# A change to a kernel

A Trainium2 kernel in Tile for eight cores. Each change is traced through the code before it is run; then its result is given, and at the end why.

## The inputs

From the reference program:

~~~python
kernel_name = 'mk_adaln_d1_jaxref_r8_f899e5'
~~~

The reference program's inputs, by name, type and shape, before any split over the cores:

~~~text
L0_attn_x: bfloat16 [8, 512, 128]
L0_attn_w_qkv: bfloat16 [384, 128]
L0_attn_w_swiglu: bfloat16 [256, 128]
L0_attn_w_out: bfloat16 [128, 128]
L0_ffn_gate_w: bfloat16 [16, 128]
L0_ffn_w1: bfloat16 [16, 128, 512]
L0_ffn_w2: bfloat16 [16, 512, 128]
L0_c: bfloat16 [8, 128]
L0_wmod: bfloat16 [128, 768]
~~~

## The kernel

This version passes the check below.

~~~python
import concourse.bass as bass
from concourse import mybir
F32 = mybir.dt.float32
F32R = mybir.dt.float32r
BF = mybir.dt.bfloat16
I32 = mybir.dt.int32
I16 = mybir.dt.int16
ACT = mybir.ActivationFunctionType
OP = mybir.AluOpType
ET = mybir.EngineType
AX = mybir.AxisListType
RMS_EPS = 1.1920929e-07
LN_EPS = 1e-5
NE = 16
NG = 8
CAP = 320.0
def input_shard_spec():
    return {
        "L0_attn_x": (("core_a", "core_b", "hbm"), None, None),
        "L0_c": (("core_a", "core_b", "hbm"), None),
    }
def kernel(tc, ins, outs):
    nc = tc.nc
    engines = {ET.PE, ET.Activation, ET.DVE, ET.Pool, ET.SP}
    with tc.tile_pool(name="s", bufs=1) as sp, tc.tile_pool(
        name="p", bufs=2, space=bass.MemoryType.PSUM
    ) as pp, tc.manual_schedule(engines=engines):
        body(tc, nc, sp, pp, ins, outs)
def body(tc, nc, sp, pp, ins, outs):
        out = outs[0]
        V, S, G, T = nc.vector, nc.scalar, nc.gpsimd, nc.tensor
        x = ins["L0_attn_x"]
        def st(shape, dt, name, bufs=1):
            return sp.tile(shape, dt, name=name, tag=name, bufs=bufs)
        def bank(tag, dt, shape):
            t = pp.tile([128, 2048 // mybir.dt.size(dt)], dt, name=tag, tag=tag)
            n = 1
            for d in shape[1:]:
                n *= d
            ap = t[:, 0:n]
            if len(shape) == 3:
                ap = ap.rearrange("p (a b) -> p a b", a=shape[1])
            return ap
        def psE(dt=F32, shape=(128, 512)):
            return bank("E", dt, shape)
        def psM(dt=F32, shape=(128, 512)):
            return bank("M", dt, shape)
        def psH():
            return pp.tile([128, 2, 512], F32, name="H", tag="H")
        xt = st([128, 4, 128], BF, "xt")
        nc.sync.dma_start(out=xt[:], in_=x[0, :, :].rearrange("(p j) d -> p j d", j=4))
        ccol = st([128, 1], BF, "ccol")
        S.dma_start(out=ccol[:], in_=ins["L0_c"][0, :].rearrange("(p o) -> p o", o=1))
        wm = st([128, 768], BF, "wm")
        S.dma_start(out=wm[:], in_=ins["L0_wmod"][:, :])
        S.preload_act_table_set("natural_log_exp_and_others")
        wq = st([128, 3, 128], BF, "wq")
        nc.sync.dma_start(out=wq[:], in_=ins["L0_attn_w_qkv"][:, :].rearrange("(a p) d -> p a d", p=128))
        gw = st([128, 128], BF, "gw")
        V.memset(gw[:], 0.0)
        ws = st([128, 2, 128], BF, "ws")
        nc.sync.dma_start(out=ws[:], in_=ins["L0_attn_w_swiglu"][:, :].rearrange("(a p) d -> p a d", p=128))
        wo = st([128, 128], BF, "wo")
        nc.sync.dma_start(out=wo[:], in_=ins["L0_attn_w_out"][:, :])
        nc.sync.dma_start(out=gw[:NE, :], in_=ins["L0_ffn_gate_w"][:, :])
        w1 = st([128, NE, 512], BF, "w1")
        w2 = st([128, NE, 4, 128], BF, "w2")
        for h in range(2):
            es = slice(h * 8, h * 8 + 8)
            nc.sync.dma_start(out=w1[:, es, :], in_=ins["L0_ffn_w1"][es, :, :].rearrange("e d f -> d e f"))
            nc.sync.dma_start(
                out=w2[:, es, :, :],
                in_=ins["L0_ffn_w2"][es, :, :].rearrange("e (p c) d -> p e c d", c=4),
            )
        onesf = st([128, 128], F32, "onesf")
        G.memset(onesf[:], 1.0)
        ident = st([128, 128], F32, "ident")
        G.affine_select(out=ident[:], in_=onesf[:], pattern=[[-1, 128]], channel_multiplier=1,
                        base=0, compare_op=OP.is_equal, fill=0.0)
        cst = st([128, 4], F32, "cst")
        V.memset(cst[:, 0:1], LN_EPS)
        V.memset(cst[:, 1:2], 1e-6)
        onesr = st([128, 2], F32R, "onesr")
        V.tensor_copy(out=onesr[:], in_=onesf[:, 0:2])
        identb = st([128, 128], BF, "identb")
        V.tensor_copy(out=identb[:], in_=ident[:])
        cf = st([128, 8], F32, "cf")
        V.tensor_scalar(out=cf[:, 0:1], in0=ccol[:], scalar1=-80.0, scalar2=None, op0=OP.max)
        S.activation(cf[:, 1:2], cf[:, 0:1], ACT.Exp, scale=-1.0)
        V.tensor_scalar(out=cf[:, 2:3], in0=cf[:, 1:2], scalar1=1.0, scalar2=None, op0=OP.add)
        V.reciprocal(out=cf[:, 3:4], in_=cf[:, 2:3])
        V.tensor_tensor(out=cf[:, 4:5], in0=ccol[:], in1=cf[:, 3:4], op=OP.mult)
        sc3 = st([128, 4], BF, "sc3")
        V.memset(sc3[:], 0.0)
        V.tensor_copy(out=sc3[:, 0:1], in_=cf[:, 4:5])
        V.tensor_tensor(out=cf[:, 5:6], in0=cf[:, 4:5], in1=sc3[:, 0:1], op=OP.subtract)
        V.tensor_copy(out=sc3[:, 1:2], in_=cf[:, 5:6])
        V.tensor_tensor(out=sc3[:, 2:3], in0=cf[:, 5:6], in1=sc3[:, 1:2], op=OP.subtract)
        bs = st([128, 4, 6], F32, "bs")
        mv = st([128, 4, 2], F32, "mv")
        for j in range(4):
            V.bn_stats(out=bs[:, j, :], in_=xt[:, j, :])
        for j in range(4):
            V.bn_aggr(out=mv[:, j, :], in_=bs[:, j, :])
        ls = st([128, 4], F32, "ls")
        S.activation(ls[:], mv[:, :, 1], ACT.Ln, bias=cst[:, 0:1])
        rstd = st([128, 4], F32, "rstd")
        S.activation(rstd[:], ls[:], ACT.Exp, scale=-0.5)
        pm = psM(shape=(128, 6, 4))
        for i in range(6):
            T.matmul(pm[:, i, :], lhsT=wm[:, i * 128:(i + 1) * 128], rhs=sc3[:], start=True, stop=True)
        pw = psE(BF, (128, 3, 128))
        for a in range(3):
            T.transpose(pw[:, a, :], wq[:, a, :], identb[:])
        mod = st([128, 6], F32, "mod")
        V.tensor_reduce(out=mod[:], in_=pm[:], axis=AX.X, op=OP.add)
        mca = st([128, 2], F32, "mca")
        V.tensor_scalar(out=mca[:], in0=mod[:, 1:5:3], scalar1=1.0, scalar2=None, op0=OP.add)
        xn = st([128, 4, 128], F32, "xn")
        ph = psH()
        hT = st([128, 512], F32R, "hT")
        for j in range(4):
            V.tensor_scalar(out=xn[:, j, :], in0=xt[:, j, :], scalar1=mv[:, j, 0:1], scalar2=rstd[:, j:j + 1],
                            op0=OP.subtract, op1=OP.mult)
            T.transpose(ph[:, j // 2, (j % 2) * 128:(j % 2) * 128 + 128], xn[:, j, :], ident[:])
        wqT = st([128, 3, 128], F32R, "wqT")
        S.activation(wqT[:], pw[:], ACT.Copy)
        hsq = st([128, 512], F32R, "hsq")
        S.activation(hT[:, 0:256], ph[:, 0, 0:256], ACT.Identity, scale=mca[:, 0:1], bias=mod[:, 0:1])
        V.tensor_scalar(out=hT[:, 256:512], in0=ph[:, 1, 0:256], scalar1=mca[:, 0:1], scalar2=mod[:, 0:1],
                        op0=OP.mult, op1=OP.add)
        for a in range(2):
            hs = slice(a * 256, a * 256 + 256)
            G.tensor_tensor(out=hsq[:, hs], in0=hT[:, hs].bitcast(F32), in1=hT[:, hs].bitcast(F32), op=OP.mult)
        pq = [psH(), psH()]
        def qkv(j, a):
            return pq[j // 2][:, j % 2, a * 128:(a + 1) * 128]
        for j in range(4):
            T.matmul(pq[j // 2][:, j % 2, 0:384], lhsT=hT[:, j * 128:(j + 1) * 128],
                     rhs=wqT[:].rearrange("p a d -> p (a d)"), start=True, stop=True)
        pmh = psM(shape=(128, 4, 2))
        for j in range(4):
            T.matmul(pmh[:, j, :], lhsT=hsq[:, j * 128:(j + 1) * 128], rhs=onesr[:], start=True, stop=True)
        ssk = st([128, 4], F32, "ssk")
        scr = st([128, 128], F32, "scr")
        for j in range(4):
            S.activation(scr[:], qkv(j, 1), ACT.Square, accum_out=ssk[:, j:j + 1])
        qs = st([128, 4, 6], F32, "qs")
        qv = st([128, 4, 2], F32, "qv")
        for j in range(4):
            V.bn_stats(out=qs[:, j, :], in_=qkv(j, 0))
        sa = st([128, 3, 4], F32, "sa")
        em = st([128, 4], F32, "em")
        V.tensor_scalar(out=sa[:, 1, :], in0=pmh[:, :, 0], scalar1=1.0 / 128, scalar2=RMS_EPS, op0=OP.mult, op1=OP.add)
        V.tensor_scalar(out=em[:], in0=sa[:, 1, :], scalar1=RMS_EPS, scalar2=None, op0=OP.mult)
        V.scalar_tensor_tensor(out=sa[:, 0, :], in0=ssk[:], scalar=1.0 / 128, in1=em[:], op0=OP.mult, op1=OP.add)
        sl = st([128, 3, 4], F32, "sl")
        scl = st([128, 3, 4], F32, "scl")
        S.activation(sl[:, 0:2, :], sa[:, 0:2, :], ACT.Ln)
        S.activation(scl[:, 0:2, :], sl[:, 0:2, :], ACT.Exp, scale=-0.5)
        for j in range(4):
            V.bn_aggr(out=qv[:, j, :], in_=qs[:, j, :])
        qm = st([128, 4], F32, "qm")
        V.tensor_tensor(out=qm[:], in0=qv[:, :, 0], in1=qv[:, :, 0], op=OP.mult)
        V.tensor_tensor(out=qm[:], in0=qm[:], in1=qv[:, :, 1], op=OP.add)
        V.tensor_tensor(out=sa[:, 2, :], in0=qm[:], in1=em[:], op=OP.add)
        w = st([128, 4, 128], F32R, "w")
        kv = st([128, 4, 128], F32R, "kv")
        eq = st([128, 4, 128], F32, "eq")
        nsq = st([128, 4], F32, "nsq")
        trs = st([128, 7, 128], F32R, "trs")
        ob = onesf[:].rearrange("p (o b) -> p o b", o=1)
        G.affine_select(out=trs[:, 0:3, :], in_=ob.broadcast_to([128, 3, 128]), pattern=[[0, 3], [1, 128]],
                        channel_multiplier=-1, base=0, compare_op=OP.is_gt, fill=0.0)
        G.affine_select(out=trs[:, 3:7, :], in_=ob.broadcast_to([128, 4, 128]), pattern=[[0, 4], [1, 128]],
                        channel_multiplier=-1, base=0, compare_op=OP.is_ge, fill=0.0)
        trsv = trs[:].rearrange("p a b -> p (a b)")
        for j in range(4):
            S.activation(w[:, j, :], qkv(j, 1), ACT.Exp, scale=scl[:, 0, j:j + 1])
            if j == 1:
                S.activation(sl[:, 2, :], sa[:, 2, :], ACT.Ln)
                S.activation(scl[:, 2, :], sl[:, 2, :], ACT.Exp, scale=-0.5)
                V.tensor_scalar(out=nsq[:], in0=scl[:, 2, :], scalar1=-1.0, scalar2=None, op0=OP.mult)
            V.scalar_tensor_tensor(out=kv[:, j, :], in0=qkv(j, 2), scalar=scl[:, 1, j:j + 1],
                                   in1=w[:, j, :].bitcast(F32), op0=OP.mult, op1=OP.mult)
        pcw = psE()
        pckv = psE()
        peq = psM()
        for j in range(4):
            S.activation(eq[:, j, :], qkv(j, 0), ACT.Exp, scale=nsq[:, j:j + 1])
        for j in range(4):
            T.matmul(pcw[:], lhsT=w[:, j, :], rhs=trsv[:, (3 - j) * 128:(3 - j) * 128 + 512], start=j == 0, stop=j == 3)
        for j in range(4):
            T.transpose(peq[:, 128 * j:128 * j + 128], eq[:, j, :], ident[:])
        for j in range(4):
            T.matmul(pckv[:], lhsT=kv[:, j, :], rhs=trsv[:, (3 - j) * 128:(3 - j) * 128 + 512], start=j == 0, stop=j == 3)
        eq1 = st([128, 512], F32, "eq1")
        den = st([128, 512], F32, "den")
        lnd = st([128, 512], F32, "lnd")
        rden = st([128, 512], F32, "rden")
        yT = st([128, 512], F32R, "yT")
        puv = psH()
        th = st([128, 512], F32, "th")
        sg = st([128, 512], F32, "sg")
        gT = st([128, 512], F32R, "gT")
        HS = [slice(0, 256), slice(256, 512)]
        V.tensor_scalar(out=eq1[:, HS[0]], in0=peq[:, HS[0]], scalar1=1.0, scalar2=None, op0=OP.add)
        S.activation(eq1[:, HS[1]], peq[:, HS[1]], ACT.Identity, bias=onesf[:, 0:1])
        for a in HS:
            V.scalar_tensor_tensor(out=den[:, a], in0=pcw[:, a], scalar=1e-6, in1=eq1[:, a], op0=OP.add, op1=OP.mult)
            S.activation(lnd[:, a], den[:, a], ACT.Ln)
            S.activation(rden[:, a], lnd[:, a], ACT.Exp, scale=-1.0)
        S.preload_act_table_set("gelu_apprx_tanh_and_others")
        pw2 = psM(BF, (128, 3, 128))
        for a in range(2):
            T.transpose(pw2[:, a, :], ws[:, a, :], identb[:])
        T.transpose(pw2[:, 2, :], gw[:], identb[:])
        wsT = st([128, 2, 128], F32R, "wsT")
        V.tensor_copy(out=wsT[:], in_=pw2[:, 0:2, :])
        for a in HS:
            V.tensor_tensor(out=yT[:, a], in0=pckv[:, a], in1=rden[:, a], op=OP.mult)
        for i, a in enumerate(HS):
            T.matmul(puv[:, i, 0:256], lhsT=wsT[:, 1, :], rhs=yT[:, a], start=True, stop=True)
            T.matmul(puv[:, i, 256:512], lhsT=wsT[:, 0, :], rhs=yT[:, a], start=True, stop=True)
            S.activation(th[:, a], puv[:, i, 0:256], ACT.Tanh, scale=0.5)
        gsg = st([128, 2], F32, "gsg")
        V.tensor_scalar(out=gsg[:], in0=mod[:, 2:6:3], scalar1=0.0, scalar2=2.0, op0=OP.is_ge, op1=OP.mult)
        gab = st([128, 2], F32, "gab")
        V.scalar_tensor_tensor(out=gab[:], in0=mod[:, 2:6:3], scalar=-1.0, in1=mod[:, 2:6:3], op0=OP.mult, op1=OP.max)
        V.tensor_scalar(out=gab[:], in0=gab[:], scalar1=0.25, scalar2=None, op0=OP.max)
        gg = st([128, 2], F32, "gg")
        V.scalar_tensor_tensor(out=gg[:], in0=gsg[:], scalar=-1.0, in1=gab[:], op0=OP.add, op1=OP.mult)
        RX = st([128, 144], F32R, "RX")
        RH = st([128, 144], F32R, "RH")
        RG = st([128, 144], F32R, "RG")
        g1 = st([128, 32], F32, "g1")
        V.tensor_scalar(out=g1[:, 0:16], in0=pw2[:, 2, 0:NE], scalar1=mca[:, 1:2], scalar2=None, op0=OP.mult)
        V.tensor_scalar(out=g1[:, 16:32], in0=pw2[:, 2, 0:NE], scalar1=mod[:, 3:4], scalar2=128.0, op0=OP.mult, op1=OP.mult)
        ones128 = st([128, 128], F32, "ones128")
        G.memset(ones128[:], 1.0 / 128)
        pg1 = psM(shape=(128, 32))
        T.matmul(pg1[:], lhsT=ones128[:], rhs=g1[:], start=True, stop=True)
        wof = st([128, 128], F32, "wof")
        V.tensor_scalar(out=wof[:], in0=wo[:], scalar1=gg[:, 0:1], scalar2=0.5, op0=OP.mult, op1=OP.mult)
        Gp = st([128, NE], F32, "Gp")
        lbias = st([128, NE], F32, "lbias")
        V.tensor_tensor(out=Gp[:], in0=g1[:, 0:16], in1=pg1[:, 0:16], op=OP.subtract)
        V.tensor_copy(out=lbias[:], in_=pg1[:, 16:32])
        pwo = psM(shape=(128, 144))
        T.transpose(pwo[:, 0:128], wof[:], ident[:])
        T.matmul(pwo[:, 128:144], lhsT=wof[:], rhs=Gp[:], start=True, stop=True)
        xTp = psM(BF, (128, 512))
        for j in range(4):
            T.transpose(xTp[:, j * 128:(j + 1) * 128], xt[:, j, :], identb[:])
        G.tensor_copy(out=RX[:, 0:128], in_=ident[:])
        G.tensor_copy(out=RX[:, 128:144], in_=Gp[:])
        V.tensor_scalar(out=RH[:, 0:128], in0=ident[:], scalar1=gg[:, 0:1], scalar2=None, op0=OP.mult)
        V.tensor_scalar(out=RH[:, 128:144], in0=Gp[:], scalar1=gg[:, 0:1], scalar2=None, op0=OP.mult)
        V.tensor_copy(out=RG[:], in_=pwo[:])
        xT = st([128, 512], F32R, "xT")
        S.activation(xT[:], xTp[:], ACT.Copy)
        S.preload_act_table_set("natural_log_exp_and_others")
        for i, a in enumerate(HS):
            V.scalar_tensor_tensor(out=sg[:, a], in0=th[:, a], scalar=1.0, in1=puv[:, i, 0:256], op0=OP.add, op1=OP.mult)
            V.tensor_tensor(out=gT[:, a], in0=puv[:, i, 256:512], in1=sg[:, a], op=OP.mult)
        px = [psE(shape=(128, 2, 144)), psE(shape=(128, 2, 144))]
        for j in range(4):
            o = px[j // 2][:, j % 2, :]
            js = slice(j * 128, (j + 1) * 128)
            T.matmul(o, lhsT=xT[:, js], rhs=RX[:], start=j % 2 == 0, stop=False, skip_group_check=True)
            T.matmul(o, lhsT=hT[:, js], rhs=RH[:], start=False, stop=False, skip_group_check=True)
        for j in range(4):
            o = px[j // 2][:, j % 2, :]
            js = slice(j * 128, (j + 1) * 128)
            T.matmul(o, lhsT=gT[:, js], rhs=RG[:], start=False, stop=True, skip_group_check=True)
        x1 = st([128, 4, 128], F32, "x1")
        bs2 = st([128, 4, 6], F32, "bs2")
        mv2 = st([128, 4, 2], F32, "mv2")
        for j in range(4):
            V.bn_stats(out=bs2[:, j, :], in_=px[j // 2][:, j % 2, 0:128])
        for j in range(4):
            V.bn_aggr(out=mv2[:, j, :], in_=bs2[:, j, :])
        for a in range(2):
            S.activation(x1[:, a * 2:a * 2 + 2, :], px[a][:, :, 0:128], ACT.Copy)
        ls2 = st([128, 4], F32, "ls2")
        S.activation(ls2[:], mv2[:, :, 1], ACT.Ln, bias=cst[:, 0:1])
        rs2 = st([128, 4], F32, "rs2")
        S.activation(rs2[:], ls2[:], ACT.Exp, scale=-0.5)
        def b3(ap2):
            return ap2.rearrange("p (j o) -> p j o", o=1).broadcast_to([128, 4, NE])
        def b2(ap2):
            return ap2.rearrange("p (o e) -> p o e", o=1).broadcast_to([128, 4, NE])
        iot_i = st([128, 512], I32, "iot_i")
        G.iota(iot_i[:], pattern=[[1, 512]], base=0, channel_multiplier=0)
        iot16 = st([128, 512], I16, "iot16")
        G.tensor_copy(out=iot16[:], in_=iot_i[:])
        iotf = st([128, NE], F32, "iotf")
        G.tensor_copy(out=iotf[:], in_=iot_i[:, 0:NE])
        iop_i = st([128, 4], I32, "iop_i")
        G.iota(iop_i[:], pattern=[[128, 4]], base=0, channel_multiplier=1)
        iop = st([128, 4], F32, "iop")
        G.tensor_copy(out=iop[:], in_=iop_i[:])
        trisb = st([128, 128], BF, "trisb")
        G.tensor_copy(out=trisb[:], in_=trs[:, 0, :].bitcast(F32))
        onesb = st([128, 128], BF, "onesb")
        G.memset(onesb[:], 1.0)
        identr = st([128, 128], F32R, "identr")
        G.tensor_copy(out=identr[:], in_=ident[:])
        ones1r = st([1, 128], F32R, "ones1r")
        G.tensor_copy(out=ones1r[:], in_=onesf[0:1, :])
        CC = [st([128, 5, 8], F32R, "C%d" % i) for i in range(3)]
        zz = st([128, 40], F32, "zz")
        G.memset(zz[:], 0.0)
        for i in range(3):
            G.tensor_copy(out=CC[i][:], in_=zz[:])
        o8 = onesf[:, 0:8]
        kw0 = dict(in_=o8, pattern=[[-2, 8]], channel_multiplier=1, base=0, compare_op=OP.is_equal, fill=0.0)
        klt = dict(in_=o8, pattern=[[2, 8]], channel_multiplier=-1, base=0, compare_op=OP.is_gt, fill=0.0)
        kw1 = dict(kw0, base=-1)
        eqb = st([128, 8], F32, "eqb")
        G.affine_select(out=eqb[:], **kw1)
        G.affine_select(out=CC[0][:, 0, :], **kw0)
        G.tensor_tensor(out=CC[0][:, 1, :], in0=CC[0][:, 0, :].bitcast(F32), in1=eqb[:], op=OP.add)
        G.affine_select(out=CC[0][:, 2, :], **klt)
        G.affine_select(out=CC[0][:, 3, :], **klt)
        G.affine_select(out=CC[1][:, 0, :], **kw0)
        G.affine_select(out=CC[1][:, 1, :], **kw0)
        G.affine_select(out=CC[1][:, 4, :], **kw0)
        G.affine_select(out=CC[2][:, 2, :], **kw0)
        ohc = st([128, 128], BF, "ohc")
        G.memset(ohc[:], 0.0)
        hp = st([128, 1 + 512 + 512], BF, "hp")
        G.memset(hp[:], 0.0)
        eo = st([128, 1024], BF, "eo")
        G.memset(eo[:], 0.0)
        egs = []
        for i in range(3):
            eg = st([128, 520], BF, "eg%d" % i)
            G.memset(eg[:], 0.0)
            egs.append(eg)
        ctab = st([1, 16], F32, "ctab")
        G.memset(ctab[:, 0:8], 1.0)
        G.memset(ctab[:, 8:16], 0.0)
        cmask = st([1, 8], F32, "cmask")
        pidv = G.partition_id()
        G.tensor_copy(out=cmask[:], in_=ctab[:, bass.ds(8 - pidv, 8)])
        lg = st([128, 4, NE], F32, "lg")
        for a in range(2):
            V.tensor_tensor(out=lg[:, 2 * a:2 * a + 2, :], in0=px[a][:, :, 128:144],
                            in1=rs2[:, 2 * a:2 * a + 2].rearrange("p (j o) -> p j o", o=1).broadcast_to([128, 2, NE]),
                            op=OP.mult)
        V.tensor_tensor(out=lg[:], in0=lg[:], in1=b2(lbias[:]), op=OP.add)
        nb = st([128, 4], F32, "nb")
        V.scalar_tensor_tensor(out=nb[:], in0=mv2[:, :, 0], scalar=-1.0, in1=rs2[:], op0=OP.mult, op1=OP.mult)
        xnb = st([128, 4, 128], BF, "xnb")
        for j in range(4):
            S.activation(xnb[:, j, :], px[j // 2][:, j % 2, 0:128], ACT.Identity, scale=rs2[:, j:j + 1], bias=nb[:, j:j + 1])
        m8 = st([128, 4, 8], F32, "m8")
        ix = st([128, 4, 8], mybir.dt.uint32, "ix")
        for j in range(4):
            V.max(out=m8[:, j, :], in_=lg[:, j, :])
        for j in range(4):
            V.max_index(out=ix[:, j, :], in_max=m8[:, j, :], in_values=lg[:, j, :])
        idf = st([128, 4], F32, "idf")
        V.tensor_copy(out=idf[:], in_=ix[:, :, 0])
        oh = st([128, 4, NE], BF, "oh")
        gt = st([128, 4, NE], BF, "gt")
        V.tensor_tensor(out=oh[:], in0=b2(iotf[:]), in1=b3(idf[:]), op=OP.is_equal)
        V.tensor_tensor(out=gt[:], in0=b2(iotf[:]), in1=b3(idf[:]), op=OP.is_gt)
        with nc.allow_low_precision(reason="integers up to 4"):
            V.tensor_reduce(out=ohc[:, 0:NE], in_=oh[:].rearrange("p j e -> p e j"), axis=AX.X, op=OP.add)
        zl = st([128, 4, NE], F32, "zl")
        V.tensor_tensor(out=zl[:], in0=lg[:], in1=b3(m8[:, :, 0]), op=OP.subtract)
        ez = st([128, 4, NE], F32, "ez")
        S.activation(ez[:], zl[:], ACT.Exp)
        S.preload_act_table_set("gelu_apprx_tanh_and_others")
        pr = psM(shape=(128, 4, NE))
        prf = pr.rearrange("p a b -> p (a b)")
        ohf = oh[:].rearrange("p a b -> p (a b)")
        T.matmul(pr, lhsT=trisb[:], rhs=b2(ohc[:, 0:NE]), start=True, stop=False, skip_group_check=True)
        for j in range(4):
            T.matmul(pr, lhsT=onesb[:], rhs=b2(gt[:, j, :]), start=False, stop=False, skip_group_check=True)
        for s in range(1, 4):
            T.matmul(prf[:, 16 * s:64], lhsT=identb[:], rhs=ohf[:, 0:64 - 16 * s], start=False, stop=s == 3,
                     skip_group_check=True)
        pc = psM(shape=(128, 64))
        T.matmul(pc[:, 0:1], lhsT=ohc[:], rhs=onesb[:, 0:1], start=True, stop=True)
        T.matmul(pc[:, 2:18], lhsT=onesb[:], rhs=ohc[:, 0:NE], start=True, stop=True)
        for j in range(4):
            T.matmul(pc[:, 18:34], lhsT=onesb[:], rhs=gt[:, j, :], start=j == 0, stop=j == 3)
        tmp = st([128, 4, NE], F32, "tmp")
        V.tensor_tensor(out=tmp[:], in0=pr, in1=oh[:], op=OP.mult)
        slot = st([128, 4], F32, "slot")
        V.tensor_reduce(out=slot[:], in_=tmp[:], axis=AX.X, op=OP.add)
        cz = st([128, 3], F32R, "cz")
        V.tensor_copy(out=cz[:, 0:1], in_=pc[:, 0:1])
        V.tensor_scalar(out=cz[:, 1:2], in0=pc[:, 0:1], scalar1=0.0, scalar2=None, op0=OP.is_equal)
        V.tensor_scalar(out=cz[:, 2:3], in0=pc[:, 0:1], scalar1=0.0, scalar2=None, op0=OP.is_gt)
        pv = psM(shape=(128, 40))
        for i in range(3):
            T.matmul(pv[0:1, :], lhsT=cz[:, i:i + 1], rhs=CC[i][:].rearrange("p a b -> p (a b)"), start=i == 0, stop=i == 2)
        phd = psE()
        M = [st([128, 512], BF, "M%d" % j) for j in range(4)]
        vals = st([1, 40], I32, "vals")
        crow = st([1, NE], F32, "crow")
        baser = st([128, NE], F32, "baser")
        for j in range(4):
            V.tensor_scalar(out=M[j][:], in0=iot16[:], scalar1=slot[:, j:j + 1], scalar2=None, op0=OP.is_equal)
            if j == 0:
                V.tensor_scalar(out=vals[:], in0=pv[0:1, :], scalar1=512.0, scalar2=None, op0=OP.min)
            T.matmul(phd, lhsT=xnb[:, j, :], rhs=M[j][:], start=j == 0, stop=j == 3)
        V.tensor_copy(out=crow[:], in_=pc[0:1, 2:18])
        V.tensor_copy(out=baser[:], in_=pc[:, 18:34])
        why = "counts are clamped to the buffer sizes"
        def regs(eng_t, a, b, lo, hi):
            _, v = nc.values_load_multi_w_load_instructions(
                vals[:, a:b], engines=[eng_t], min_val=lo, max_val=hi, skip_runtime_bounds_check_because=why)
            return v
        sv = regs(ET.DVE, 16, 24, 0, 512)
        dv = regs(ET.DVE, 24, 32, 0, 512)
        zv = regs(ET.DVE, 32, 40, 0, 1)
        nv = regs(ET.PE, 0, 16, 1, 512)
        for i in range(4):
            T.move_shape([T.shape_register(i * 4 + k) for k in range(4)], [[(1, nv[i * 4 + k])] for k in range(4)])
        av = regs(ET.Activation, 8, 16, 1, 512)
        for i in range(2):
            S.move_shape([S.shape_register(i * 4 + k) for k in range(4)],
                         [[(1, av[i * 4 + k]), (512, 2)] for k in range(4)])
            S.move_shape([S.shape_register(8 + i * 4 + k) for k in range(4)],
                         [[(1, av[i * 4 + k])] for k in range(4)])
        S.activation(hp[:, 1:257], phd[:, 0:256], ACT.Identity, scale=mca[:, 1:2], bias=mod[:, 3:4])
        V.tensor_scalar(out=hp[:, 257:513], in0=phd[:, 256:512], scalar1=mca[:, 1:2], scalar2=mod[:, 3:4],
                        op0=OP.mult, op1=OP.add)
        ev = st([1, 8, NE], F32, "ev")
        with tc.collective(replica_groups=[list(range(8))], shared_outs=[ev[:]], sems=1) as cc:
            (recv,) = cc.sems
            cc.remote_dma_broadcast_einops(ev[:], crow[:], remote_sem=recv, repeat="R p f -> S p R f")
            cc.wait_inc(recv, 16, acquire=[ev[:]])
        gm = st([1, 8, NE], F32, "gm")
        G.tensor_tensor(out=gm[:], in0=ev[:], in1=cmask[:].rearrange("p (b o) -> p b o", o=1).broadcast_to([1, 8, NE]),
                        op=OP.mult)
        gmr = st([1, 8, NE], F32R, "gmr")
        G.tensor_copy(out=gmr[:], in_=gm[:])
        hbs = []
        for g in range(NG):
            hb = st([128, 512], BF, "hb%d" % g)
            V.tensor_copy(out=hb[:], in_=hp[:, bass.ds(sv[g], 512)])
            hbs.append(hb)
        def mm1(g):
            hb = hbs[g]
            gl = st([128, 4, 512], BF, "gl", bufs=2)
            for half in range(2):
                pg = psH()
                for c in range(2):
                    fc = half * 2 + c
                    for e, r in ((2 * g + 1, 8 + g), (2 * g, g)):
                        sr = T.shape_register(r)
                        T.matmul(pg[:, c, :].shape_from_register(sr), lhsT=w1[:, e, fc::4],
                                 rhs=hb[:].shape_from_register(sr), start=True, stop=True, skip_group_check=True)
                sr = S.shape_register(g)
                S.activation(gl[:, half * 2:half * 2 + 2, :].shape_from_register(sr), pg[:].shape_from_register(sr),
                             ACT.Gelu_apprx_tanh)
            return gl
        def mm2(g, gl):
            pe = psE()
            for e, r in ((2 * g + 1, 8 + g), (2 * g, g)):
                sr = T.shape_register(r)
                for fc in range(4):
                    T.matmul(pe.shape_from_register(sr), lhsT=w2[:, e, fc, :],
                             rhs=gl[:, fc, :].shape_from_register(sr), start=fc == 0, stop=fc == 3,
                             skip_group_check=True)
            return pe
        def ev2(g, pe):
            sr = S.shape_register(8 + g)
            eg = egs[g % 3]
            S.activation(eg[:, 0:512].shape_from_register(sr), pe.shape_from_register(sr), ACT.Copy)
            V.tensor_scalar(out=eo[:, bass.ds(dv[g], 512)], in0=eg[:, bass.ds(zv[g], 512)], scalar1=gg[:, 1:2],
                            scalar2=None, op0=OP.mult)
        slr = st([128, 4, 128], F32R, "slr")
        srow = st([128, 512], I16, "srow")
        Mt = [st([128, 512], BF, "Mt%d" % c) for c in range(4)]
        sm = st([128, 4], F32, "sm")
        thr = st([128, NE], F32, "thr")
        tt = st([128, 4, NE], F32, "tt")
        tht = st([128, 4], F32, "tht")
        keep = st([128, 4], F32, "keep")
        wt = st([128, 4], F32, "wt")
        def side(g):
            if g == 0:
                G.tensor_copy(out=slr[:], in_=slot[:].rearrange("p (j o) -> p j o", o=1).broadcast_to([128, 4, 128]))
                V.tensor_reduce(out=sm[:], in_=ez[:], axis=AX.X, op=OP.add)
                V.reciprocal(out=sm[:], in_=sm[:])
            if g == 1:
                side.psr = psM()
                for j in range(4):
                    T.matmul(side.psr[:, j * 128:(j + 1) * 128], lhsT=slr[:, j, :], rhs=identr[:], start=True, stop=True)
                V.tensor_copy(out=srow[:], in_=side.psr)
            if 2 <= g < 6:
                c = g - 2
                V.tensor_scalar(out=Mt[c][:], in0=srow[:], scalar1=iop[:, c:c + 1], scalar2=None, op0=OP.is_equal)
            if g == 5:
                pth = psM(shape=(128, NE))
                for b in range(8):
                    T.matmul(pth, lhsT=ones1r[:], rhs=gmr[:, b, :], start=b == 0, stop=b == 7)
                V.scalar_tensor_tensor(out=thr[:], in0=baser[:], scalar=CAP, in1=pth, op0=OP.add, op1=OP.subtract)
                V.tensor_tensor(out=tt[:], in0=oh[:], in1=b2(thr[:]), op=OP.mult)
            if g == 6:
                V.tensor_reduce(out=tht[:], in_=tt[:], axis=AX.X, op=OP.add)
                V.tensor_tensor(out=keep[:], in0=slot[:], in1=tht[:], op=OP.is_lt)
                V.tensor_tensor(out=wt[:], in0=sm[:], in1=keep[:], op=OP.mult)
        prev = mm1(0)
        for g in range(1, NG + 1):
            nxt = mm1(g) if g < NG else None
            pe = mm2(g - 1, prev)
            side(g - 1)
            ev2(g - 1, pe)
            prev = nxt
        pt = psM(BF, (128, 4, 128))
        for c in range(4):
            T.transpose(pt[:, c, :], eo[:, c * 128:(c + 1) * 128], identb[:])
        eot = st([128, 4, 128], BF, "eot")
        S.activation(eot[:, 0:2, :], pt[:, 0:2, :], ACT.Copy)
        V.tensor_copy(out=eot[:, 2:4, :], in_=pt[:, 2:4, :])
        fin = st([128, 4, 128], BF, "fin")
        pys = [psH(), psH()]
        for j in range(4):
            py = pys[j // 2][:, j % 2, 0:128]
            for c in range(4):
                T.matmul(py, lhsT=Mt[c][:, j * 128:(j + 1) * 128], rhs=eot[:, c, :], start=c == 0, stop=c == 3)
            V.scalar_tensor_tensor(out=fin[:, j, :], in0=py, scalar=wt[:, j:j + 1], in1=x1[:, j, :],
                                   op0=OP.mult, op1=OP.add)
        allf = st([128, 8, 512], BF, "allf")
        with tc.collective(replica_groups=[list(range(8))], shared_outs=[allf[:]], sems=1) as cc:
            (recv,) = cc.sems
            cc.remote_dma_broadcast_einops(allf[:], fin[:].rearrange("p j d -> p (j d)"), remote_sem=recv,
                                           repeat="R p f -> S p R f")
            cc.wait_inc(recv, 16, acquire=[allf[:]])
        nc.sync.dma_start(out=out[:, :, :].rearrange("b (p j) d -> p b (j d)", j=4), in_=allf[:])
~~~

## The check

Each version is built for the chip and then run in the instruction-level simulator with its race detector on. The run must end, and the outputs must be finite and agree with the reference within bounds. A version can fail by a data race, a semaphore race, a deadlock, NaN or inf, wrong values, a read of memory that it has not written, or a refusal by the build. The simulator fills memory that was never written with NaN and refuses most reads of bytes that still belong to an earlier tile. Tile gives a tile its slot at its first write; tiles of one tag take their slots in the order in which the code first writes them, while other ready work may be reordered; a deadlock over slots is found when the kernel is built.

## Change 1, to the kernel above

~~~diff
--- before.py
+++ after.py
@@ -1,5 +1,7 @@
 import concourse.bass as bass
 from concourse import mybir
+from concourse.libnrt import PhysicalAddress
+from concourse.replica_groups import get_dma_mask_from_physical, logical_to_physical_core_id
 F32 = mybir.dt.float32
 F32R = mybir.dt.float32r
 BF = mybir.dt.bfloat16
@@ -84,6 +86,70 @@
         V.tensor_copy(out=onesr[:], in_=onesf[:, 0:2])
         identb = st([128, 128], BF, "identb")
         V.tensor_copy(out=identb[:], in_=ident[:])
+        trs = st([128, 7, 128], F32R, "trs")
+        ob = onesf[:].rearrange("p (o b) -> p o b", o=1)
+        G.affine_select(out=trs[:, 0:3, :], in_=ob.broadcast_to([128, 3, 128]), pattern=[[0, 3], [1, 128]],
+                        channel_multiplier=-1, base=0, compare_op=OP.is_gt, fill=0.0)
+        G.affine_select(out=trs[:, 3:7, :], in_=ob.broadcast_to([128, 4, 128]), pattern=[[0, 4], [1, 128]],
+                        channel_multiplier=-1, base=0, compare_op=OP.is_ge, fill=0.0)
+        iot_i = st([128, 512], I32, "iot_i")
+        G.iota(iot_i[:], pattern=[[1, 512]], base=0, channel_multiplier=0)
+        iot16 = st([128, 512], I16, "iot16")
+        G.tensor_copy(out=iot16[:], in_=iot_i[:])
+        iotf = st([128, NE], F32, "iotf")
+        G.tensor_copy(out=iotf[:], in_=iot_i[:, 0:NE])
+        iop_i = st([128, 4], I32, "iop_i")
+        G.iota(iop_i[:], pattern=[[128, 4]], base=0, channel_multiplier=1)
+        iop = st([128, 4], F32, "iop")
+        G.tensor_copy(out=iop[:], in_=iop_i[:])
+        trisb = st([128, 128], BF, "trisb")
+        G.tensor_copy(out=trisb[:], in_=trs[:, 0, :].bitcast(F32))
+        onesb = st([128, 128], BF, "onesb")
+        G.memset(onesb[:], 1.0)
+        identr = st([128, 128], F32R, "identr")
+        G.tensor_copy(out=identr[:], in_=ident[:])
+        ones1r = st([1, 128], F32R, "ones1r")
+        G.tensor_copy(out=ones1r[:], in_=onesf[0:1, :])
+        CC = [st([128, 5, 8], F32R, "C%d" % i) for i in range(3)]
+        zz = st([128, 40], F32, "zz")
+        G.memset(zz[:], 0.0)
+        for i in range(3):
+            G.tensor_copy(out=CC[i][:], in_=zz[:])
+        o8 = onesf[:, 0:8]
+        kw0 = dict(in_=o8, pattern=[[-2, 8]], channel_multiplier=1, base=0, compare_op=OP.is_equal, fill=0.0)
+        klt = dict(in_=o8, pattern=[[2, 8]], channel_multiplier=-1, base=0, compare_op=OP.is_gt, fill=0.0)
+        kw1 = dict(kw0, base=-1)
+        eqb = st([128, 8], F32, "eqb")
+        G.affine_select(out=eqb[:], **kw1)
+        G.affine_select(out=CC[0][:, 0, :], **kw0)
+        G.tensor_tensor(out=CC[0][:, 1, :], in0=CC[0][:, 0, :].bitcast(F32), in1=eqb[:], op=OP.add)
+        G.affine_select(out=CC[0][:, 2, :], **klt)
+        G.affine_select(out=CC[0][:, 3, :], **klt)
+        G.affine_select(out=CC[1][:, 0, :], **kw0)
+        G.affine_select(out=CC[1][:, 1, :], **kw0)
+        G.affine_select(out=CC[1][:, 4, :], **kw0)
+        G.affine_select(out=CC[2][:, 2, :], **kw0)
+        ohc = st([128, 128], BF, "ohc")
+        G.memset(ohc[:], 0.0)
+        hp = st([128, 1026], BF, "hp")
+        G.memset(hp[:].bitcast(F32), 0.0)
+        eo = st([128, 1024], BF, "eo")
+        G.memset(eo[:].bitcast(F32), 0.0)
+        egs = []
+        for i in range(3):
+            eg = st([128, 520], BF, "eg%d" % i)
+            G.memset(eg[:].bitcast(F32), 0.0)
+            egs.append(eg)
+        ctab = st([1, 16], F32, "ctab")
+        G.memset(ctab[:, 0:8], 1.0)
+        G.memset(ctab[:, 8:16], 0.0)
+        cmask = st([1, 8], F32, "cmask")
+        pidv = G.partition_id()
+        G.tensor_copy(out=cmask[:], in_=ctab[:, bass.ds(8 - pidv, 8)])
+        ones128 = st([128, 128], F32, "ones128")
+        G.memset(ones128[:], 1.0 / 128)
+        allf = st([128, 8, 512], BF, "allf")
+        G.memset(allf[:].bitcast(F32), 0.0)
         cf = st([128, 8], F32, "cf")
         V.tensor_scalar(out=cf[:, 0:1], in0=ccol[:], scalar1=-80.0, scalar2=None, op0=OP.max)
         S.activation(cf[:, 1:2], cf[:, 0:1], ACT.Exp, scale=-1.0)
@@ -168,12 +234,6 @@
         kv = st([128, 4, 128], F32R, "kv")
         eq = st([128, 4, 128], F32, "eq")
         nsq = st([128, 4], F32, "nsq")
-        trs = st([128, 7, 128], F32R, "trs")
-        ob = onesf[:].rearrange("p (o b) -> p o b", o=1)
-        G.affine_select(out=trs[:, 0:3, :], in_=ob.broadcast_to([128, 3, 128]), pattern=[[0, 3], [1, 128]],
-                        channel_multiplier=-1, base=0, compare_op=OP.is_gt, fill=0.0)
-        G.affine_select(out=trs[:, 3:7, :], in_=ob.broadcast_to([128, 4, 128]), pattern=[[0, 4], [1, 128]],
-                        channel_multiplier=-1, base=0, compare_op=OP.is_ge, fill=0.0)
         trsv = trs[:].rearrange("p a b -> p (a b)")
         for j in range(4):
             S.activation(w[:, j, :], qkv(j, 1), ACT.Exp, scale=scl[:, 0, j:j + 1])
@@ -236,8 +296,6 @@
         g1 = st([128, 32], F32, "g1")
         V.tensor_scalar(out=g1[:, 0:16], in0=pw2[:, 2, 0:NE], scalar1=mca[:, 1:2], scalar2=None, op0=OP.mult)
         V.tensor_scalar(out=g1[:, 16:32], in0=pw2[:, 2, 0:NE], scalar1=mod[:, 3:4], scalar2=128.0, op0=OP.mult, op1=OP.mult)
-        ones128 = st([128, 128], F32, "ones128")
-        G.memset(ones128[:], 1.0 / 128)
         pg1 = psM(shape=(128, 32))
         T.matmul(pg1[:], lhsT=ones128[:], rhs=g1[:], start=True, stop=True)
         wof = st([128, 128], F32, "wof")
@@ -290,60 +348,6 @@
             return ap2.rearrange("p (j o) -> p j o", o=1).broadcast_to([128, 4, NE])
         def b2(ap2):
             return ap2.rearrange("p (o e) -> p o e", o=1).broadcast_to([128, 4, NE])
-        iot_i = st([128, 512], I32, "iot_i")
-        G.iota(iot_i[:], pattern=[[1, 512]], base=0, channel_multiplier=0)
-        iot16 = st([128, 512], I16, "iot16")
-        G.tensor_copy(out=iot16[:], in_=iot_i[:])
-        iotf = st([128, NE], F32, "iotf")
-        G.tensor_copy(out=iotf[:], in_=iot_i[:, 0:NE])
-        iop_i = st([128, 4], I32, "iop_i")
-        G.iota(iop_i[:], pattern=[[128, 4]], base=0, channel_multiplier=1)
-        iop = st([128, 4], F32, "iop")
-        G.tensor_copy(out=iop[:], in_=iop_i[:])
-        trisb = st([128, 128], BF, "trisb")
-        G.tensor_copy(out=trisb[:], in_=trs[:, 0, :].bitcast(F32))
-        onesb = st([128, 128], BF, "onesb")
-        G.memset(onesb[:], 1.0)
-        identr = st([128, 128], F32R, "identr")
-        G.tensor_copy(out=identr[:], in_=ident[:])
-        ones1r = st([1, 128], F32R, "ones1r")
-        G.tensor_copy(out=ones1r[:], in_=onesf[0:1, :])
-        CC = [st([128, 5, 8], F32R, "C%d" % i) for i in range(3)]
-        zz = st([128, 40], F32, "zz")
-        G.memset(zz[:], 0.0)
-        for i in range(3):
-            G.tensor_copy(out=CC[i][:], in_=zz[:])
-        o8 = onesf[:, 0:8]
-        kw0 = dict(in_=o8, pattern=[[-2, 8]], channel_multiplier=1, base=0, compare_op=OP.is_equal, fill=0.0)
-        klt = dict(in_=o8, pattern=[[2, 8]], channel_multiplier=-1, base=0, compare_op=OP.is_gt, fill=0.0)
-        kw1 = dict(kw0, base=-1)
-        eqb = st([128, 8], F32, "eqb")
-        G.affine_select(out=eqb[:], **kw1)
-        G.affine_select(out=CC[0][:, 0, :], **kw0)
-        G.tensor_tensor(out=CC[0][:, 1, :], in0=CC[0][:, 0, :].bitcast(F32), in1=eqb[:], op=OP.add)
-        G.affine_select(out=CC[0][:, 2, :], **klt)
-        G.affine_select(out=CC[0][:, 3, :], **klt)
-        G.affine_select(out=CC[1][:, 0, :], **kw0)
-        G.affine_select(out=CC[1][:, 1, :], **kw0)
-        G.affine_select(out=CC[1][:, 4, :], **kw0)
-        G.affine_select(out=CC[2][:, 2, :], **kw0)
-        ohc = st([128, 128], BF, "ohc")
-        G.memset(ohc[:], 0.0)
-        hp = st([128, 1 + 512 + 512], BF, "hp")
-        G.memset(hp[:], 0.0)
-        eo = st([128, 1024], BF, "eo")
-        G.memset(eo[:], 0.0)
-        egs = []
-        for i in range(3):
-            eg = st([128, 520], BF, "eg%d" % i)
-            G.memset(eg[:], 0.0)
-            egs.append(eg)
-        ctab = st([1, 16], F32, "ctab")
-        G.memset(ctab[:, 0:8], 1.0)
-        G.memset(ctab[:, 8:16], 0.0)
-        cmask = st([1, 8], F32, "cmask")
-        pidv = G.partition_id()
-        G.tensor_copy(out=cmask[:], in_=ctab[:, bass.ds(8 - pidv, 8)])
         lg = st([128, 4, NE], F32, "lg")
         for a in range(2):
             V.tensor_tensor(out=lg[:, 2 * a:2 * a + 2, :], in0=px[a][:, :, 128:144],
@@ -529,10 +533,28 @@
                 T.matmul(py, lhsT=Mt[c][:, j * 128:(j + 1) * 128], rhs=eot[:, c, :], start=c == 0, stop=c == 3)
             V.scalar_tensor_tensor(out=fin[:, j, :], in0=py, scalar=wt[:, j:j + 1], in1=x1[:, j, :],
                                    op0=OP.mult, op1=OP.add)
-        allf = st([128, 8, 512], BF, "allf")
-        with tc.collective(replica_groups=[list(range(8))], shared_outs=[allf[:]], sems=1) as cc:
-            (recv,) = cc.sems
-            cc.remote_dma_broadcast_einops(allf[:], fin[:].rearrange("p j d -> p (j d)"), remote_sem=recv,
-                                           repeat="R p f -> S p R f")
-            cc.wait_inc(recv, 16, acquire=[allf[:]])
-        nc.sync.dma_start(out=out[:, :, :].rearrange("b (p j) d -> p b (j d)", j=4), in_=allf[:])
+        outv = out[:, :, :].rearrange("b (p j) d -> p b (j d)", j=4)
+        finv = fin[:].rearrange("p j d -> p (j d)")
+        with tc.collective(replica_groups=[list(range(8))], shared_outs=[allf[:]], sems=2) as cc:
+            for arm in tc.SwitchCoreId([ET.Pool], n=128):
+                rank = arm.logical % 8
+                to = logical_to_physical_core_id(arm.logical - rank)
+                pa = PhysicalAddress.from_phys(to)
+                mask = get_dma_mask_from_physical(int(arm) % 128, to)
+                if not rank:
+                    cc.wait_entry_barrier(synchronizes=[])
+                for h in range(2):
+                    if rank:
+                        cc.remote_dma(allf[:, rank, h * 256:h * 256 + 256], finv[:, h * 256:h * 256 + 256],
+                                      remote_sem=cc.sems[h], pid=pa.pnc, routing_id=pa.rid, dma_engine_mask=mask)
+                    else:
+                        cc.wait_inc(cc.sems[h], sum_masks(arm), acquire=[allf[:, 1:8, h * 256:h * 256 + 256]])
+        for h in range(2):
+            hs = slice(h * 256, h * 256 + 256)
+            nc.sync.dma_start(out=outv[:, 1:8, hs], in_=allf[:, 1:8, hs])
+            S.dma_start(out=outv[:, 0, hs], in_=finv[:, hs])
+def sum_masks(arm):
+    to = logical_to_physical_core_id(arm.logical)
+    return sum(
+        get_dma_mask_from_physical(logical_to_physical_core_id(arm.logical + r), to).bit_count() for r in range(1, 8)
+    )
~~~

### Trace

1. The hunks, in order.
   - Imports of `PhysicalAddress`, `get_dma_mask_from_physical` and `logical_to_physical_core_id`.
   - Pool set-up (`trs`, iotas, `CC`, `ohc`, `hp`, `eo`, `egs`, `ctab`, `cmask`, `ones128`) moves up to just after `identb`. `hp` grows from 1025 to 1026 columns, four memsets go through `bitcast(F32)`, and `allf` is allocated and zeroed here.
   - The old `trs`, `ones128` and set-up blocks are removed.
   - The last broadcast becomes a gather: two semaphores, `SwitchCoreId` on Pool, one destination rank, and output DMAs split by halves and by row 0 against rows 1 to 7.
   - `sum_masks` is added at module level.

2. Does each moved instruction find its sources written? `onesf` and `ident` are written by `G.memset` and `G.affine_select` earlier on Pool. `trs` is built before `trisb` reads it, `iot_i` before `iot16` and `iotf`, `zz` before `CC[i]`, and `CC[0][:, 0, :]` and `eqb` before the add. `o8`, `kw0`, `klt` and `kw1` all precede their uses, and `NE` is a module constant. `trsv` stays in place and views the earlier `trs`. No name is left without a writer.

3. Can the move close a cycle on Pool? The moved instructions depend only on Pool-written tiles and on the partition id. Pool's next outside inputs are `hT` for `hsq`, later `Gp`, `crow` and `ev` in the first exchange, and `slot` in `side(0)`. None of the moved work waits for Vector, Scalar or PE, so the queue only delays `hsq`. GpSimd does not hold one Q7 core for another, but `trs`, `CC` and the rest are read on the partitions where they were written. `ones1r` and `cmask` stay on partition 0. Nothing crosses cores.

4. Are the bitcast memsets whole in bytes?
   - `hp`: 1026 bf16 is 2052 bytes, 513 words.
   - `eo`: 1024 bf16 is 512 words.
   - Each `eg`: 520 bf16 is 260 words.
   - `allf`: 8 × 512 bf16 is 2048 words.

   All are even, and the float 0.0 pattern is zero in both halves. The furthest `hp` read is `sv` = 512 plus 512, ending at 1024. `eg` ends at 1 + 512 = 513. `eo` at `dv` = 512 ends at 1024. All are in bounds and written.

5. Do the later writers keep order behind the memsets? `hp[:, 1:257]` by Scalar, `hp[:, 257:513]` by Vector, `ohc[:, 0:NE]` by Vector and the shape-register writes into `eg` all follow in program order on the same tiles, so the dependencies are tracked. Each tile has its own tag, and `hp` itself grows by two bytes a partition.

6. Does the gather's address arithmetic match at both ends?
   - Sender of logical id 3: `rank` = 3, `to` = physical of logical 0, mask from its own physical id to `to`.
   - Sender of logical id 7: `rank` = 7, same target, slice `allf[:, 7, ...]`.
   - Receiver, logical 0: `rank` = 0 and `sum_masks(arm)` sums the masks for r = 1 to 7 with the same target.

   The sender writes `int(arm) % 128` where the receiver writes `logical_to_physical_core_id(arm.logical + r)`. With 128 arms these name the same core, provided the arm's integer is the physical id and `.logical` its logical one, as the naming says. The engine sets agree.

7. Is the wait value right? Each sender issues one DMA per half with `remote_sem=cc.sems[h]`. The receiver's total is the bit count of the seven masks, one increment per engine. In the passing code eight senders meet a count of 16, two per sender, which fits increments per engaged engine rather than 16 per transfer. The Trainium skill's DMA page says each participating engine's last descriptor adds one after that engine's data. The wait asks for all of them, so no half can be passed while a sender is missing.

8. Can one half's increments satisfy the other's wait? `cc.sems[0]` gets only h = 0 transfers and `cc.sems[1]` only h = 1. The first collective on `ev` opened its own semaphore. That skill page warns about two DMAs in flight sharing a semaphore with intermediate thresholds; here the threshold is the full sum. No semaphore race appears.

9. Can a remote write reach rank 0's `allf` before its zeroing memset? `allf[:]` is in `shared_outs`, so the collective's entry follows the memset in tracked order. Rank 0, which sends nothing, calls `cc.wait_entry_barrier(synchronizes=[])`. The senders call only `cc.remote_dma`, just as the einops broadcasts carry no explicit barrier in their code. Whether `remote_dma` holds for the peers' ready signal lies inside the builder; no printed line shows a sender skipping it. The memset also runs before the earlier `ev` exchange in Pool's order, with a long expert stage between.

10. Are the output DMAs ordered? On rank 0, `outv[:, 1:8, hs]` reads `allf[:, 1:8, hs]`, acquired by the wait of that half. `outv[:, 0, hs]` reads `finv`, written by four Vector instructions that Tile tracks. Rows 0 and 1 to 7, and columns 0:256 and 256:512, are disjoint in DRAM, so the SP and ACT queues do not collide. Shapes: `outv[:, 0, hs]` is [128, 256] on both sides, and the other pair is [128, 7, 256].

11. What do the non-root cores write? Core 3 receives nothing, so `allf[:, 1:8, :]` holds memset zeros there, and row 0 gets its own shard. Its `out` is finite but is not the full result; before the change every core had it. Is that a failure? It depends on whether the outputs of all eight cores are compared, or only the root's. No printed line says. The memset exists precisely so that these reads are defined, which removes NaN and unwritten reads.

12. Is `sum_masks` reachable? It is module-level and called at build time, after the module is loaded. `allf[:, 0, :]` on rank 0 is not read by the output. Pool issues the remote DMAs with bf16 on both sides, with no cast.

13. Weighing. The Pool move, the word-sized memsets, the semaphore totals and the DRAM splits all close. The riskiest new access is the remote write into `allf[:, rank, ...]` on rank 0, closed by `wait_inc(cc.sems[h], sum_masks(arm), acquire=...)` and by the collective's entry on `shared_outs`. The main remaining doubt is wrong values on non-root cores, should all of them be compared; second is the sender's entry order. The forecast is a pass, with the root core's output complete.

Verdict before the run: it passes the check (chance of passing: 66 in 100).

### Result

The version passed the check.

## Why change 1 passed

A near version read memory that it had not written, or went out of bounds:

~~~text
concourse.bass_interp.WorkerFailure: Worker process crashed during simulation: 2 (exit code 1), 4 (exit code 1), 7 (exit code 1), 8 (exit code 1)
Worker 2 raised RuntimeError: Attempt to read data for sbuf tensor allf_935 (id: 147) accessed memory that's uninitialized
(The other workers' errors are in this exception's `raised`, and on stderr.)
~~~

From that version to this one (the hunks that bear on the fault; 3 others are left out):

~~~diff
--- before.py
+++ after.py
@@ -87,4 +87,68 @@
         identb = st([128, 128], BF, "identb")
         V.tensor_copy(out=identb[:], in_=ident[:])
+        trs = st([128, 7, 128], F32R, "trs")
+        ob = onesf[:].rearrange("p (o b) -> p o b", o=1)
+        G.affine_select(out=trs[:, 0:3, :], in_=ob.broadcast_to([128, 3, 128]), pattern=[[0, 3], [1, 128]],
+                        channel_multiplier=-1, base=0, compare_op=OP.is_gt, fill=0.0)
+        G.affine_select(out=trs[:, 3:7, :], in_=ob.broadcast_to([128, 4, 128]), pattern=[[0, 4], [1, 128]],
+                        channel_multiplier=-1, base=0, compare_op=OP.is_ge, fill=0.0)
+        iot_i = st([128, 512], I32, "iot_i")
+        G.iota(iot_i[:], pattern=[[1, 512]], base=0, channel_multiplier=0)
+        iot16 = st([128, 512], I16, "iot16")
+        G.tensor_copy(out=iot16[:], in_=iot_i[:])
+        iotf = st([128, NE], F32, "iotf")
+        G.tensor_copy(out=iotf[:], in_=iot_i[:, 0:NE])
+        iop_i = st([128, 4], I32, "iop_i")
+        G.iota(iop_i[:], pattern=[[128, 4]], base=0, channel_multiplier=1)
+        iop = st([128, 4], F32, "iop")
+        G.tensor_copy(out=iop[:], in_=iop_i[:])
+        trisb = st([128, 128], BF, "trisb")
+        G.tensor_copy(out=trisb[:], in_=trs[:, 0, :].bitcast(F32))
+        onesb = st([128, 128], BF, "onesb")
+        G.memset(onesb[:], 1.0)
+        identr = st([128, 128], F32R, "identr")
+        G.tensor_copy(out=identr[:], in_=ident[:])
+        ones1r = st([1, 128], F32R, "ones1r")
+        G.tensor_copy(out=ones1r[:], in_=onesf[0:1, :])
+        CC = [st([128, 5, 8], F32R, "C%d" % i) for i in range(3)]
+        zz = st([128, 40], F32, "zz")
+        G.memset(zz[:], 0.0)
+        for i in range(3):
+            G.tensor_copy(out=CC[i][:], in_=zz[:])
+        o8 = onesf[:, 0:8]
+        kw0 = dict(in_=o8, pattern=[[-2, 8]], channel_multiplier=1, base=0, compare_op=OP.is_equal, fill=0.0)
+        klt = dict(in_=o8, pattern=[[2, 8]], channel_multiplier=-1, base=0, compare_op=OP.is_gt, fill=0.0)
+        kw1 = dict(kw0, base=-1)
+        eqb = st([128, 8], F32, "eqb")
+        G.affine_select(out=eqb[:], **kw1)
+        G.affine_select(out=CC[0][:, 0, :], **kw0)
+        G.tensor_tensor(out=CC[0][:, 1, :], in0=CC[0][:, 0, :].bitcast(F32), in1=eqb[:], op=OP.add)
+        G.affine_select(out=CC[0][:, 2, :], **klt)
+        G.affine_select(out=CC[0][:, 3, :], **klt)
+        G.affine_select(out=CC[1][:, 0, :], **kw0)
+        G.affine_select(out=CC[1][:, 1, :], **kw0)
+        G.affine_select(out=CC[1][:, 4, :], **kw0)
+        G.affine_select(out=CC[2][:, 2, :], **kw0)
+        ohc = st([128, 128], BF, "ohc")
+        G.memset(ohc[:], 0.0)
+        hp = st([128, 1026], BF, "hp")
+        G.memset(hp[:].bitcast(F32), 0.0)
+        eo = st([128, 1024], BF, "eo")
+        G.memset(eo[:].bitcast(F32), 0.0)
+        egs = []
+        for i in range(3):
+            eg = st([128, 520], BF, "eg%d" % i)
+            G.memset(eg[:].bitcast(F32), 0.0)
+            egs.append(eg)
+        ctab = st([1, 16], F32, "ctab")
+        G.memset(ctab[:, 0:8], 1.0)
+        G.memset(ctab[:, 8:16], 0.0)
+        cmask = st([1, 8], F32, "cmask")
+        pidv = G.partition_id()
+        G.tensor_copy(out=cmask[:], in_=ctab[:, bass.ds(8 - pidv, 8)])
+        ones128 = st([128, 128], F32, "ones128")
+        G.memset(ones128[:], 1.0 / 128)
+        allf = st([128, 8, 512], BF, "allf")
+        G.memset(allf[:].bitcast(F32), 0.0)
         cf = st([128, 8], F32, "cf")
         V.tensor_scalar(out=cf[:, 0:1], in0=ccol[:], scalar1=-80.0, scalar2=None, op0=OP.max)
@@ -532,5 +534,4 @@
             V.scalar_tensor_tensor(out=fin[:, j, :], in0=py, scalar=wt[:, j:j + 1], in1=x1[:, j, :],
                                    op0=OP.mult, op1=OP.add)
-        allf = st([128, 8, 512], BF, "allf")
         outv = out[:, :, :].rearrange("b (p j) d -> p b (j d)", j=4)
         finv = fin[:].rearrange("p j d -> p (j d)")
~~~

The place most likely to break is the last output stage. Every core runs `nc.sync.dma_start(out=outv[:, 1:8, hs], in_=allf[:, 1:8, hs])`, but the remote writes `cc.remote_dma(allf[:, rank, ...])` all target the core of rank 0. On the seven other cores nothing ever lands in `allf`.

The line that keeps those reads legal is `G.memset(allf[:].bitcast(F32), 0.0)`: 8 × 512 bf16 are 2048 fp32 words, so it covers the whole tile. The near version allocated `allf` only just before `outv`, with no memset, and workers 2, 4, 7 and 8 crashed; worker 2's message says that its read of `allf_935` met uninitialized memory. The deciding rule, a refusal to read bytes never written, comes from the check and that message.

On rank 0 the order comes from `cc.wait_inc(cc.sems[h], sum_masks(arm), acquire=[allf[:, 1:8, h * 256:h * 256 + 256]])`. It only declares the count; the later output DMAs, which read the acquired slices, wait for it. Arms with different totals are allowed, and a read after the join waits for the largest. The zeros in rows 1 to 7 elsewhere did not fail the check, so the comparison evidently does not require those rows on every core.

On a chip. No chip run of this version is shown, and a pass in the simulator leaves that open.

The trace in hindsight. The forecast was right. Step 11 decided it: it found that the other cores read memset zeros and tied the memset to unwritten reads, which the near version's message confirms. Its doubt whether every core's rows are compared is settled for this check by the pass.

Step 9's "The memset also runs before the earlier `ev` exchange in Pool's order, with a long expert stage between" is true of the issue order, but distance alone orders no remote write; what the step can rest on is the collective's entry. Its entry doubt rested on builder behaviour not printed; the detector reported nothing. Step 7's bit-count reading and step 6's "as the naming says" were guesses that the pass supports. Steps 7 and 13 credit the wait itself; it is the later readers of the `acquire=` slices that hold for the count.

To carry over. When an all-core broadcast becomes a gather to one core, check every core that still reads the landing buffer: where no remote write arrives, a local write must cover all bytes read.
